# A change to a kernel

A Trainium2 kernel in raw Bass. Each change is traced through the code before it is run; then its result is given, and at the end why.

## The inputs

From the reference program:

~~~python
kernel_name = 'mk_cond_resid_d2_seqx_r2_b5b44a'
~~~

The reference program's inputs, by name, type and shape:

~~~text
x: float32 [8, 1024, 512]
cond_2048: float32 [8, 1024]
L0_cond_q_weight: float32 [512, 512]
L0_cond_k_weight: float32 [512, 512]
L0_cond_v_weight: float32 [512, 512]
L0_cond_w_weight: float32 [512, 512]
L0_cond_u_weight: float32 [512, 512]
L1_cond_W_in: float32 [2048, 512]
L1_cond_W_conv: float32 [1024, 1, 4]
L1_cond_b_conv: float32 [1024]
L1_cond_ln_g: float32 [1024]
L1_cond_ln_b: float32 [1024]
L1_cond_W_xproj: float32 [48, 1024]
L1_cond_W_dt: float32 [16, 16]
L1_cond_b_dt: float32 [16]
L1_cond_A_log: float32 [16]
L1_cond_D: float32 [1024]
L1_cond_W_out: float32 [512, 1024]
~~~

## The kernel

This version passes the check below. Parts that the changes do not touch are left out, as marked.

~~~python
from collections import deque
from contextlib import ExitStack
from itertools import count
import numpy as np
import concourse.bass as bass
from concourse import mybir
F32 = mybir.dt.float32
F32R = mybir.dt.float32r
BF16 = mybir.dt.bfloat16
ACT = mybir.ActivationFunctionType
ALU = mybir.AluOpType
AX = mybir.AxisListType
P = 128
HID = 512
HEADS = 16
DH = HID // HEADS
GH = P // DH
GROUPS = HEADS // GH
# ... lines 19 to 29 left out
UNIT = 8
HALVES = (slice(0, BANK), slice(BANK, 2 * BANK))
# ... lines 32 to 39 left out
class Plan:
# ... lines 41 to 44 left out
    def put(self, piece, signals=()):
        assert piece not in self.place, piece
        self.place[piece] = len(self.pieces)
        self.pieces.append(piece)
        for name, by in signals:
            if name not in self.sems:
                self.sems[name] = self.ctx.enter_context(self.nc.semaphore(f"{self.name}_{name}"))
                self.counts[name] = ([], [])
            at, value = self.counts[name]
            value.append((value[-1] if value else 0) + by)
            at.append(self.place[piece])
    def carry(self, name, sem, value):
        self.sems[name], self.counts[name] = sem, ([-1], [value])
    def before(self, name, piece):
        if name not in self.counts:
            return 0
        at, value = self.counts[name]
        n = bisect_left(at, self.place[piece])
        return value[n - 1] if n else 0
# ... lines 64 to 69 left out
class Waits:
    def __init__(self, engine):
        self.engine, self.met = engine, {}
    def wait_ge(self, sem, value):
        if value > 0 and value > self.met.get(sem.name, 0):
            self.met[sem.name] = value
            self.engine.wait_ge(sem, value)
LOAD_AHEAD = 8
PE_LATE = 0.2
class Order:
    ENGINES = ("PE", "ACT", "DVE", "POOL", "SP")
    def __init__(self, plan, banks, lag):
        self.plan, self.lag = plan, lag
        self.now = dict.fromkeys(self.ENGINES, 0.0)
        self.free = dict.fromkeys(range(banks), 0.0)
        self.done, self.lanes, self.step = {}, [], -1
        self.warm, self.last = None, {"DVE": deque(maxlen=12), "ACT": deque(maxlen=12)}
        self.port, self.open, self.before, self.late = {"DVE": 0.0, "POOL": 0.0}, None, None, None
# ... lines 88 to 91 left out
        for item in items:
# ... lines 93 to 97 left out
    def ready(self, item):
        at = 0.0
        for piece in item["after"]:
            if piece not in self.done:
                return None
            engine, end = self.done[piece]
# ... lines 104 to 159 left out
        self.plan.warm[piece] = m, max(seen)[1] if seen else None
        self.plan.put(piece)
        self.now["PE"] = self.free[m] = start + took
    def place(self, item, engine, start):
        plan, piece, group = self.plan, item["piece"], item["group"]
# ... lines 165 to 168 left out
        plan.put(piece, [(name.format(m=m), by) for name, by in item["signals"]])
        end = start + item["took"]
# ... lines 171 to 188 left out
def item(engine, took, piece, after=(), signals=(), take=None, group=None, give=False, lands=0.0, step=None, port=False,
         hot=False):
    return {"engine": engine, "took": took, "piece": piece, "after": after, "signals": signals, "take": take,
            "group": group, "give": give, "lands": lands, "step": step, "due": 0.0, "side": False,
            "port": port, "hot": hot}
# ... lines 194 to 199 left out
def attention_plan(plan, B, TT, NQ):
    plan.bank = {}
    order = Order(plan, 8, (0.2, 0.2))
    EXP, SIDE = (0, 1, 2, 3), (2, 3, 4, 5)
    U, n_steps = B * GROUPS, NQ * TT
# ... lines 205 to 208 left out
        out, put = lane()
# ... lines 210 to 221 left out
    def normalise_batch(b):
        out, put = lane()
        for tt in range(TT):
            s = tt % 2
            if b:
                old = ("nb_nrm", b, tt - 2) if tt > 1 else ("sb_st", b, TT - 2 + tt)
                put("SP", 0.6, ("nb_ld", b, tt), (old,), [(f"ld_xn{s}", 16)], lands=3.0)
                put("POOL", 1.3, ("nb_mul", b, tt), (("nb_ld", b, tt),), [("pool_n", 1)])
            old = ("nb_tr", b, tt - 1) if tt else ("nb_tr", b - 1, TT - 1)
            put("ACT", 0.8, ("nb_nrm", b, tt), (("nb_mul", b, tt), ("sb_r", b)) * (b > 0) + ((old,) if b or tt else ()),
                [("act_n", 1)])
            g = ("nb_tr", b, tt)
            put("PE", 0.5, g, (("nb_nrm", b, tt),), [("pe_m{m}", 1)], take=SIDE, group=g)
            put("ACT", 0.6, ("nb_ev", b, tt), (g,) + ((("pm", b * GROUPS - 1, 2 * NQ - 1, HT - 1),) if b else ()),
                [("act_m{m}", 1)], group=g, give=True)
        return out
    def make_values(b):
        out, put = lane()
        put("SP", 0.6, ("mv_row", b), (("mv_o", b - 1, TT - 1),) if b else (("nb_ev", 0, TT - 1),),
            [("ld_vrow", 16)], lands=3.0)
        first = () if b else (("pm", 0, 2 * NQ - 1, HT - 1),)
        used = tuple(("C", b * GROUPS - 2 - k, n_steps - 1) for k in range(3)) if b else ()
        used += (("sk_tr", b - 1, TT - 1),) if b else ()
        for tt in range(TT):
            g = ("mv", b, tt)
            for it in range(HT):
                put("PE", 0.88, ("mv_mm", b, tt, it), first + tuple(("nb_ev", b, t) for t in range(tt + 1)),
                    [("pe_m{m}", 1)] if it == HT - 1 else [], take=SIDE if it == 0 else None, group=g)
            put("DVE", 0.9, ("mv_o", b, tt), (("mv_mm", b, tt, HT - 1), ("mv_row", b)) + used, [("dve_v", 1), ("dve_m{m}", 1)],
                group=g, give=True)
        return out
    def skip_path(b):
        out, put = lane()
        for tt in range(TT):
            s = tt % 2
            old = ("sk_st", b, tt - 2) if tt > 1 else ("sk_st", b - 1, TT - 2 + tt)
            put("SP", 0.6, ("sk_ld", b, tt), (old,) if b or tt > 1 else (), [(f"ld_sk{s}", 16)], lands=3.0)
            g = ("sk_tr", b, tt)
            put("PE", 0.5, g, (("mv_o", b, TT - 1),), [("pe_m{m}", 1)], take=SIDE, group=g)
            old = ("sk_mm", b, tt - 1, HT - 1) if tt else ("sk_mm", b - 1, TT - 1, HT - 1)
            put("ACT", 0.6, ("sk_c", b, tt), (g,) + ((old,) if b or tt else ()), [("act_m{m}", 1)], group=g, give=True)
            g = ("sk", b, tt)
            for it in range(HT):
                put("PE", 0.88, ("sk_mm", b, tt, it), (("sk_c", b, tt), ("sw", b, 1, HT - 1)),
                    [("pe_m{m}", 1)] if it == HT - 1 else [], take=SIDE if it == 0 else None, group=g)
            put("DVE", 0.7, ("sk_o", b, tt), (("sk_mm", b, tt, HT - 1), ("sk_ld", b, tt)), [("dve_m{m}", 1)], group=g, give=True)
            put("SP", 0.6, ("sk_st", b, tt), (("sk_o", b, tt),), [(f"st_xs{s}", 16)], lands=4.0)
        return out
    def scale_weights(b, n):
        out, put = lane()
        last = ("f_mm", "sk_mm")[n]
        put("SP", 1.2, ("sw_ld", b, n), (("sw", b - 1, n, HT - 1), (last, b - 1, TT - 1, HT - 1)) if b else (),
            [(f"ld_row{n}", 16), (f"ld_wwu{n}", 16)], lands=6.0)
        for ot in range(HT):
            put("POOL", 1.3, ("sw", b, n, ot), (("sw_ld", b, n),), [("pool_w", 1)])
        return out
    def finish_batch(b):
        out, put = lane()
        for tt in range(TT):
            s = tt % 2
            old = ((kind, b, tt - 2) if tt > 1 else (kind, b - 1, TT - 2 + tt) for kind in ("f_st", "f_tr"))
            put("SP", 0.6, ("f_ld", b, tt), (("sk_st", b, tt),) + (tuple(old) if b or tt > 1 else ()), [(f"ld_xf{s}", 16)],
                lands=3.0)
            g = ("f", b, tt)
            for it in range(HT):
                put("PE", 0.88, ("f_mm", b, tt, it), (("D", (b + 1) * GROUPS - 1, NQ - 1), ("sw", b, 0, HT - 1)),
                    [("pe_m{m}", 1)] if it == HT - 1 else [], take=SIDE if it == 0 else None, group=g)
            put("DVE", 0.7, ("f_add", b, tt), (("f_mm", b, tt, HT - 1), ("f_ld", b, tt)), [("dve_m{m}", 1)], group=g, give=True)
            put("SP", 0.6, ("f_st", b, tt), (("f_add", b, tt),), [(f"st_x2{s}", 16)], lands=4.0)
            g = ("f_tr", b, tt)
            put("PE", 0.5, g, (("f_add", b, tt),), [("pe_m{m}", 1)], take=SIDE, group=g)
            old = ("f_sT", b, tt - 1) if tt else ("f_sT", b - 1, TT - 1)
            put("ACT", 0.6, ("f_c", b, tt), (g,) + ((old,) if b or tt else ()), [("act_m{m}", 1)], group=g, give=True)
            put("SP", 0.6, ("f_sT", b, tt), (("f_c", b, tt),), [("st_x2T", 16)], lands=4.0)
        return out
    def project(u):
        out, put = lane()
        put("SP", 1.2, ("wqk", u), (("pm", u - 1, 2 * NQ - 1, HT - 1),) if u else (), [("ld_wqk0", 16), ("ld_wqk1", 16)], lands=4.0)
        for k in range(2 * NQ):
            g = ("pm", u, k)
            for it in range(HT):
                put("PE", 0.88, ("pm", u, k, it), (("wqk", u),) + tuple(("nb_ev", u // GROUPS, t) for t in range(TT)),
                    [("pe_m{m}", 1)] if it == HT - 1 else [], take=SIDE if it == 0 else None, group=g)
            old = ("cat", u, k - 2) if k > 1 else ("cat", u - 1, 2 * NQ - 2 + k)
            put("ACT", 0.6, ("hi", u, k), (("pm", u, k, HT - 1),) + (((*old, 0), (*old, 1)) if u or k > 1 else ()),
                [("act_hi", 1)])
            put("DVE", 0.76, ("lo", u, k), (("hi", u, k),), [("dve_m{m}", 1)], group=g, give=True)
            for part, engine in enumerate(("SP", "ACT")):
                put(engine, 3.3, ("cat", u, k, part), (("lo", u, k),) + ((("S", u - 2, n_steps - 1, GH - 1),) if u > 1 else ()),
                    [(f"ld_hat{k}{part}", 96)], lands=3.0)
        return out
    def maxima(u):
        out, put = lane()
        for j in range(GH * n_steps):
            g = ("mx", u, j)
            _, _, qc, kc = score_tile(j, TT, NQ)
# ... lines 318 to 324 stand in the diff
        put("DVE", 0.3, ("ml", u), (("mh", u),), [("dve_m{m}", 1)], group=g, give=True)
        put("SP", 1.2, ("mst", u), (("ml", u),) + ((("S", u - 2, n_steps - 1, GH - 1),) if u > 1 else ()),
            [(f"ld_mrow{u % 2}", 32)], lands=4.0)
        return out
    def attend(u):
        out, put_ = lane()
        b, g = divmod(u, GROUPS)
        def put(t, *a, **k):
            put_(*a, **k)
            out[-1]["due"] = u * n_steps + t - 1.0
        for n in range(n_steps + 3):
            if n < n_steps:
# ... lines 337 to 340 left out
                else:
                    v = u * n_steps + n - 2
                    v -= 2 if v % TT == 0 else 0
                    last = ("N", v // n_steps, v % n_steps // TT) if v % TT == TT - 1 else None
                    old = lambda h: (("C", v // n_steps, v % n_steps), last or ("A", v // n_steps, v % n_steps, h)) if v >= 0 else ()
                for h in range(GH):
                    s = ("S", u, n, h)
                    put(n, "PE", 0.24, s, (("mst", u),) if n == 0 else (), [("pe_m{m}", 1)], take=EXP, group=s,
                        step=u * n_steps + n)
                    put(n, "ACT", 0.6, ("E", u, n, h), (s,) + old(h), [("act_m{m}", 1)], group=s, give=True)
            if 0 < n <= n_steps:
                k = n - 1
                c, kt = divmod(k, TT)
                put(n - 0.5, "PE", 1.0, ("C", u, k), tuple(("E", u, k, h) for h in range(GH)) + (("mv_o", b, TT - 1),),
                    [("pe_av", 1)], take=(6 + (u * NQ + c) % 2,) if kt == 0 else None, group=("av", u, c))
                if 0 < kt < TT - 1:
                    for h in range(GH):
                        put(n - 0.5, "POOL", 1.28, ("A", u, k, h), (("E", u, k, h),) + (
                            (("C", u, k - 1),) if kt == 1 else (("A", u, k - 1, h),)), [("pool_acc", 1)])
            if n and n % TT == 0:
                c = n // TT - 1
                g = ("N", u, c)
                put(n, "PE", 1.95, g, tuple(("A", u, c * TT + TT - 2, h) for h in range(GH)), [("pe_m{m}", 1)], take=SIDE, group=g)
# ... lines 364 to 369 left out
    for items in (normalise_batch(0), make_values(0), project(0), maxima(0)):
# ... lines 371 to 375 left out
    order.lane(whole)
    for u in range(U):
# ... lines 378 to 398 stand in the diff
    def __init__(self, nc, ctx, d, ident, ones32, B, S):
        self.d, self.ident, self.ones32 = d, ident, ones32
        self.B, self.TT, self.QC = B, S // P, min(BANK, S)
# ... lines 402 to 405 left out
        TT, QC, NQ = self.TT, self.QC, self.NQ
# ... lines 407 to 419 left out
        self.mx2 = sb("mx2", [P, GH * TT, NQ])
        self.mx = sb("mx", [P, GH * TT])
        self.mrow = sb("mrow", [GH * TT, 2, P], F32R)
# ... lines 423 to 425 left out
        self.acc = sb("acc", [P, 2, GH, QC])
# ... lines 427 to 431 left out
        self.rows = sbs("rows", [B, 3, HID])
        setup.close()
        self.qhat = sb("qhat", [P, 2, GH, S], F32R)
        self.khat = sb("khat", [P, 2, GH, S], F32R)
        self.prob = sb("prob", [P, 2 * GH, QC])
# ... lines 437 to 442 left out
        self.plan = Plan(nc, ctx, "a")
        attention_plan(self.plan, B, TT, NQ)
        self.sem = self.plan.sems
# ... lines 446 to 457 left out
    def empty(self, w, m, piece):
        for name in (f"act_m{m}", f"dve_m{m}"):
            w.wait_ge(self.sem.get(name), self.plan.before(name, piece))
# ... lines 461 to 471 left out
        plan, sem = self.plan, self.sem
        c, n = divmod(k, 2)
        s, to = u % 2, (self.qhat, self.khat)[n]
# ... lines 475 to 485 left out
        B, TT, plan, sem = self.B, self.TT, self.plan, self.sem
# ... lines 487 to 501 left out
        d, sem, w = self.d, self.sem, Waits(sp)
# ... lines 503 to 514 left out
    def sync(self, sp):
        d, sem, plan, w, TT, QC = self.d, self.sem, self.plan, Waits(sp), self.TT, self.QC
        tiles = lambda a: a.rearrange("(t p) o -> p t o", p=P)
        for p in plan.pieces:
            kind, *at = p
            if kind == "sb_row":
                b, = at
                w.wait_ge(sem["s_pool"], TT)
                w.wait_ge(sem["pool_n"], plan.before("pool_n", p))
# ... lines 524 to 541 left out
            elif kind == "mv_row":
                b, = at
                w.wait_ge(sem["dve_v"], plan.before("dve_v", p))
                if b == 0:
                    w.wait_ge(sem["s_dve"], 6)
                    sp.dma_start(d["rows"], self.rows[:, :, :]).then_inc(sem["st_rows"], 16)
                    w.wait_ge(sem["st_rows"], 16)
                sp.dma_start(self.brow[:, 1, :], d["rows"][b, 0].partition_broadcast(P)).then_inc(sem["ld_vrow"], 16)
            elif kind == "sw_ld":
                b, n = at
                w.wait_ge(sem["pool_w"], plan.before("pool_w", p))
                sp.dma_start(self.brow[:, 2 + n, :], d["rows"][b, 1 + n].partition_broadcast(P)).then_inc(
# ... lines 554 to 557 left out
            elif kind == "sk_ld":
                b, tt = at
                s = tt % 2
                w.wait_ge(sem[f"st_xs{s}"], plan.before(f"st_xs{s}", p))
# ... lines 562 to 576 left out
            elif kind == "f_st":
# ... lines 578 to 580 left out
                sp.dma_start(d["x2"][b, tt * P:(tt + 1) * P, :], self.xf[:, s, :]).then_inc(sem[f"st_x2{s}"], 16)
# ... lines 582 to 608 left out
        sem, w, B = self.sem, Waits(pe), self.B
# ... lines 610 to 627 left out
    def tensor(self, pe):
        sem, plan, w, TT, QC = self.sem, self.plan, Waits(pe), self.TT, self.QC
        ident, bank = self.ident, self.bank
        w.wait_ge(sem["s_dve"], 5)
        for p in plan.pieces:
# ... lines 633 to 708 left out
            elif kind == "mt":
                u, = at
                m = plan.bank[p]
                w.wait_ge(sem["dve_mx"], plan.after("dve_mx", ("mxr", u)))
                self.empty(w, m, p)
                pe.transpose(bank[m][0:GH * TT, 0:P], self.mx[:, :], ident[:, :]).then_inc(sem[f"pe_m{m}"], 1)
# ... lines 715 to 725 left out
            elif kind == "C":
# ... lines 727 to 732 left out
                for h in range(GH):
                    self.of_bank(w, "act", ("S", u, n, h), ("E", u, n, h))
                    of = self.acc[:, a, h, :] if kt == 0 else self.prob[:, (n % 2) * GH + h, :]
                    mm = pe.matmul(bank[6 + a][h * DH:(h + 1) * DH, 0:QC], self.value(b, kt, g)[:, h * DH:(h + 1) * DH],
                                   of, start=kt == 0, stop=kt == TT - 1)
# ... lines 738 to 753 left out
    def scalar_setup(self, act):
        sem, w = self.sem, Waits(act)
# ... lines 756 to 768 left out
        for j in range(3):
            w.wait_ge(sem["s_dve"], (3, 4, 5)[j])
            act.activation(self.rows[:, j, :], self.rows[:, j, :], ACT.Sqrt).then_inc(sem["s_act"], 1)
    def scalar(self, act):
        sem, plan, w, TT, QC, bank = self.sem, self.plan, Waits(act), self.TT, self.QC, self.bank
        w.wait_ge(sem["x_dve"], 2 * TT + 3)
        for p in plan.pieces:
# ... lines 776 to 810 left out
            elif kind == "f_c":
# ... lines 812 to 814 left out
                w.wait_ge(sem["st_x2T"], plan.before("st_x2T", p))
# ... lines 816 to 829 left out
            elif kind == "mh":
# ... lines 831 to 836 left out
                act.activation(self.mrow[:, 0, :], bank[m][0:GH * TT, 0:P], ACT.Copy, scale=-1.0).then_inc(
# ... lines 838 to 862 left out
            elif kind == "R":
# ... lines 864 to 866 left out
                w.wait_ge(sem.get("dve_norm"), plan.before("dve_norm", p))
                act.activation(self.rsum[:, :], bank[m][:, 0:QC], ACT.Copy).then_inc(sem[f"act_m{m}"], 1)
    def vector_setup(self, dve):
        sem, w, B, TT = self.sem, Waits(dve), self.B, self.TT
# ... lines 871 to 888 left out
        for j in range(3):
            w.wait_ge(sem["s_pe"], 2 + j)
            dve.tensor_scalar(self.rows[:, j, :], self.misc[(j + 1) % 2][0:B, :], EPS_DEMOD, None, ALU.add).then_inc(
                sem["s_dve"], 1)
        w.wait_ge(sem["s_act"], 10)
        dve.reciprocal(self.rows[:, :, :], self.rows[:, :, :]).then_inc(sem["x_dve"], 1)
        w.wait_ge(sem["ld_s2"], 16)
        w.wait_ge(sem["x_dve"], 2 * TT + 4)
        dve.tensor_tensor(self.rows[:, 0, :], self.rows[:, 0, :], self.s2row[:, :], ALU.mult).then_inc(sem["s_dve"], 1)
    def vector(self, dve):
        sem, plan, w, TT, QC, bank = self.sem, self.plan, Waits(dve), self.TT, self.QC, self.bank
        for p in plan.pieces:
# ... lines 901 to 956 left out
            elif kind == "mr":
                u, j = at
                m = plan.bank["mx", u, j]
                h, qt, _, c = score_tile(j, TT, self.NQ)
                self.of_bank(w, "pe", ("mx", u, j), ("mx", u, j))
                w.wait_ge(sem.get("dve_mx"), plan.before("dve_mx", p))
                dve.tensor_reduce(self.mx2[:, h * TT + qt, c:c + 1], bank[m][:, 0:QC], AX.X, ALU.max).then_inc(
                    sem[f"dve_m{m}"], 1)
            elif kind == "mxr":
# ... lines 966 to 970 left out
                dve.tensor_reduce(self.mx[:, :], self.mx2[:, :, :], AX.X, ALU.max).then_inc(sem["dve_mx"], 1)
# ... lines 972 to 994 left out
        sem, w = self.sem, Waits(pool)
# ... lines 996 to 999 left out
    def gpsimd(self, pool):
        sem, plan, w, TT = self.sem, self.plan, Waits(pool), self.TT
# ... lines 1002 to 1004 left out
        for p in plan.pieces:
# ... lines 1006 to 1019 left out
            elif kind == "A":
# ... lines 1021 to 1028 left out
                pool.tensor_tensor(self.acc[:, a, h, :], self.acc[:, a, h, :], self.prob[:, (n % 2) * GH + h, :],
                                   ALU.add).then_inc(sem["pool_acc"], 1)
LAST_ROOMS = (6,), (0, 1, 2, 3, 4, 5), (7,)
PARTS, EARLY = 4, 6
# ... lines 1033 to 1039 stand in the diff
def room_before(i, b, room, NCH, B):
    if i == NCH - 1:
        at = LAST_ROOMS[room].index(b)
# ... lines 1043 to 1047 left out
def scan_plan(plan, B, NCH, TOK):
    HB, HC = B // 2, TOK // 2
    plan.bank, plan.pace, plan.diag = {}, {}, []
# ... lines 1051 to 1054 left out
    def expand(i, some):
        done = lambda k: (("out", (i - 1) * TOK + WIDE * k + WIDE - 4),) if i else ()
        return [item("POOL", 1.27, ("ex", i, WIDE * k // HC, k % (HC // WIDE)), (("d3", i),) + done(k), [("pool_ex", 1)], port=True)
                for k in some]
    def prepare():
        out = []
        put = lambda *a, **k: out.append(item(*a, **k))
# ... lines 1062 to 1072 left out
        put("DVE", 1.0, ("g0",), tuple(("f_mm", tt, HT - 1) for tt in range(NCH)), [("dve_set", 1)])
        return out
    def outputs(tiles):
        out = []
        put = lambda *a, **k: out.append(item(*a, **k))
        for tt in tiles:
            s = tt % 2
            put("SP", 0.6, ("f_ld", tt), (("f_st", tt - 2), ("f_tr", tt - 2)) if tt > 1 else (), [(f"ld_xf{s}", 16)], lands=3.0)
# ... lines 1081 to 1091 left out
    def convolve(i, banks, halves=range(2)):
        out = []
        put = lambda *a, **k: out.append(item(*a, **k))
        read = lambda i, hb, ct: (("cm", i, hb, ct, TAPS - 1) if by_matmul(i, hb, ct) else ("tap", i, hb, ct, TAPS - 2),)
        for hb in halves:
            old = (i - 1 + hb, 1 - hb)
            was = lambda *piece: (piece,) if i or hb else ()
            turned = (("f_sT", i),) if hb else ()
            put("SP", 2.0 if i or hb else 0.1, ("lx", i, hb), was("xr", *old, CT - 1, HT - 1) + turned, [("ld_x2T", 16 * HT)],
                lands=5.0 if i or hb else 0.1)
# ... lines 1102 to 1161 left out
    def rows(i, banks):
        out = []
        put = lambda *a, **k: out.append(item(*a, **k))
        for hb in range(2):
            old = (i - 1 + hb, 1 - hb)
            was = lambda *piece: (piece,) if i or hb else ()
            for bb in range(HB + 1):
                if bb < HB:
# ... lines 1170 to 1174 left out
                    for half in range(2):
                        put("POOL", 1.27, ("a3", i, hb, bb, half), (("a2", i, hb, bb, half),) + (
                            (("sdx", i, hb, bb - 1),) if bb else was("sdx", *old, HB - 1)), [("pool_x", 1)], port=True)
# ... lines 1178 to 1180 left out
                    put("SP", 0.55, ("sdx", i, hb, bb), (("a3", i, hb, bb, 1),), [("st_dx", 16)], lands=4.0)
                if bb:
                    bb -= 1
                    put("ACT", 1.06, ("hi", i, hb, bb), (("a2", i, hb, bb, 1),) + (
                        (("shi", i, hb, bb - 2), ("lo", i, hb, bb - 2, 1)) if bb > 1 else was("shi", *old, HB - 2 + bb)),
                        [("act_hi", 1)])
                    put("ACT", 1.06, ("sq", i, hb, bb), (("a2", i, hb, bb, 1),) + was("nmul", *old), [("act_sq", 1)])
                    put("SP", 0.55, ("shi", i, hb, bb), (("hi", i, hb, bb),), [(f"st_xhi{bb % 2}", 16)], lands=4.0)
                    put("SP", 0.55, ("slo", i, hb, bb), (("lo", i, hb, bb, 1),), [(f"st_xlo{bb}", 16)], lands=4.0)
# ... lines 1190 to 1200 left out
    def gates():
        out = []
        put = lambda *a, **k: out.append(item(*a, **k))
        for b in range(B):
            was = lambda *piece: (piece,) if b else ()
            put("SP", 0.6, ("lz", b), was("zm", b - 1, 1, HT - 1), [("ld_gx0", 16)], lands=7.0)
            for half in range(2):
# ... lines 1208 to 1211 left out
                put("ACT", 0.6, ("zo", b, half), (("zm", b, half, HT - 1),) + was("sz", b - 1), [("act_m{m}", 1)], group=g, give=True)
            put("SP", 0.6, ("sz", b), (("zo", b, 1),), [("st_z", 16)], lands=4.0)
        return out
    def back():
        out = []
# ... lines 1217 to 1229 stand in the diff
                ("yo", 2): (("xr", i, 1, CT - 1, HT - 1),)}
        def gate_rows(b):
            had = room_before(i, b, room, NCH, B)
            put("SP", 0.6, ("fg", i, b, room), (("gm", *had, 1, HT - 1, room),) if had else (("zm", B - 1, 1, HT - 1),), [(f"ld_gx{room}", 16)], lands=7.0)
        for n in range(len(batches) + 1):
            if n < len(batches):
                b = batches[n]
                had = room_before(i, b, room, NCH, B)
                was = lambda kind, *at, end=None: ((kind, *had, *at, room) + (() if end is None else (end,)),) if had else ()
                if not final and n == 0:
                    gate_rows(b)
                if not final:
                    for half in range(2):
                        g = ("gm", i, b, half, room)
                        for it in range(HT):
                            put("PE", 0.88, ("gm", i, b, half, it, room), (("fg", i, b, room),),
                                [("pe_m{m}", 1)] if it == HT - 1 else [], take=banks if it == 0 else None, group=g)
# ... lines 1247 to 1257 stand in the diff
                for half in range(2):
                    put("POOL", 1.27, ("fs", i, b, room, half), (("fy", i, b, room, half), gate), [(f"pool_y{room}", 1)],
                        port=True)
            if not final and n == 0 and len(batches) > 1:
                gate_rows(batches[1])
            if n:
# ... lines 1264 to 1270 stand in the diff
                    g = ("yt", i, b, half, room)
                    put("PE", 0.45, g, (("fs", i, b, room, 1),), [("pe_m{m}", 1)], take=banks, group=g)
                    put("ACT", 0.6, ("yo", i, b, half, room), (g,) + (was("om", CT - 1) or once.get(("yo", room), ())),
                        [("act_m{m}", 1)], group=g, give=True)
                g = ("om", i, b, room)
                for ct in range(CT):
                    put("PE", 0.88, ("om", i, b, ct, room), (("yo", i, b, ct // 4, room),),
# ... lines 1278 to 1284 stand in the diff
        def put(t, engine, took, piece, after, signals, **k):
            out.append(item(engine, took, piece, after, signals, **k))
            out[-1]["due"] = t - 3.0
        def load(n):
            i = n * UNIT // TOK
            rows = tuple((kind, i, hb, bb) for kind in ("shi", "slo") for hb in range(2) for bb in range(HB))
            put(n * UNIT - 12.0, "SP", 2.2, ("lu", n), (rows if n * UNIT % TOK == 0 else ()) + (
                (("x", (n - 1) * UNIT - 2),) if n > 1 else (("rest",),)), [(f"ld_sx{n % 2}", 64)], lands=5.0)
            out[-1]["due"], out[-1]["side"] = n * UNIT - LOAD_AHEAD, True
        def x_of(t):
            put(t - 3.0, "PE", 0.45, ("x", t), (("lu", t // UNIT),) + ((("q", t - 1),) if t else ()), [("pe_xps", 1)], hot=True)
# ... lines 1296 to 1298 left out
        for t in range(last):
# ... lines 1300 to 1305 left out
            if t % 4 == 3:
                n, slot = t // UNIT, t % UNIT // 4
# ... lines 1308 to 1312 left out
                if slot:
                    put(t, "ACT", 0.6, ("ysb", n), (("out", t - 3),) + ((("sty", n - 2),) if n > 1 else ()), [("act_m{m}", 1)],
                        group=("y", n), give=True)
                    put(t, "SP", 2.3, ("sty", n), (("ysb", n),), [(f"st_y{n % 2}", 64)], lands=4.0)
                    out[-1]["due"], out[-1]["side"] = t + 3.0, True
            n = (t + 2) // UNIT + 2
            if (t + 2) % UNIT == UNIT - 1 and n < last // UNIT:
# ... lines 1320 to 1348 left out
    for room, some in enumerate(LAST_ROOMS):
# ... lines 1350 to 1352 left out
class Scan:
    def __init__(self, nc, ctx, d, ident, B, S, first):
        self.d, self.ident, self.B, self.first = d, ident, B, first
        self.TOK = P
        self.NCH, self.HB, self.HC = S // P, B // 2, P // 2
        TOK, HB, HC = self.TOK, self.HB, self.HC
# ... lines 1359 to 1394 left out
        self.dx = sb("dx", [P, DIN])
# ... lines 1396 to 1405 left out
        self.sx = sb("sx", [P, 2, UNIT // 2, BANK], F32R)
# ... lines 1407 to 1419 left out
        self.room = (
            {"y": y_t[:, :], "dx": dx_t[:, :], "sg": sg[:, :], "ygT": ygT[:, :, :], "x2": x2_t[:, :],
             "x2T": x2T_t[:, :, :]},
            {"y": xhi[:, 0, :], "dx": self.dx[:, :], "ygT": xhi[:, 1, :].rearrange("p (a q) -> p a q", a=CT),
             "x2": cv[:, 0:HID]},
            {"y": xr[:, 0:DIN], "dx": sg[:, :], "ygT": self.x2T[:, 0:2, :, :].rearrange("p a b q -> p (a b) q"),
             "x2": cv[:, HID:2 * HID]})
        self.gate = [self.xn[:, b, :] if b < HB else flat(self.xc[:, 2 * (b - HB):2 * (b - HB) + 2, :, :]) for b in range(B)]
        self.plan = Plan(nc, ctx, "s")
# ... lines 1429 to 1431 left out
        self.sem = self.plan.sems
# ... lines 1433 to 1438 left out
    def empty(self, w, m, piece):
        for name in (f"act_m{m}", f"dve_m{m}"):
            w.wait_ge(self.sem.get(name), self.plan.before(name, piece))
        place = self.plan.place
        for p in self.plan.given.get(m, ()):
            if p[0] == "silu" and place[p] < place[piece]:
                w.wait_ge(self.sem["act_silu"], self.plan.after("act_silu", p))
# ... lines 1446 to 1453 stand in the diff
        if by_matmul(i, hb, ct):
            self.of_bank(w, "pe", ("cm", i, hb, ct), ("cm", i, hb, ct, TAPS - 1))
# ... lines 1456 to 1461 left out
    def dve_signals(self, p):
        kind, at = p[0], p[1:]
        banks = {"oo": ("om", *at), "pjo": ("pj", *at)}
        return (f"dve_m{self.plan.bank[banks[kind]]}",) if kind == "oo" else ({
# ... lines 1466 to 1469 left out
        plan = self.first.plan
        for name in plan.counts:
            w.wait_ge(self.first.sem[name], plan.total(name))
    def sync(self, sp):
        d, sem, plan, w, B, TOK, HB = self.d, self.sem, self.plan, Waits(sp), self.B, self.TOK, self.HB
# ... lines 1475 to 1488 left out
        for p in plan.pieces:
# ... lines 1490 to 1503 left out
            elif kind == "sdx":
                i, hb, bb = at
                w.wait_ge(sem["pool_x"], plan.after("pool_x", ("a3", i, hb, bb, 1)))
                sp.dma_start(d["dx"][hb * HB + bb, i * TOK:(i + 1) * TOK, :], self.dx[:, :]).then_inc(sem["st_dx"], 16)
# ... lines 1508 to 1517 left out
            elif kind == "lu":
                n, = at
                i, s, t0 = n * UNIT // TOK, n % 2, n * UNIT
# ... lines 1521 to 1524 left out
                if n > 1:
                    w.wait_ge(sem["pe_xps"], plan.after("pe_xps", ("x", (n - 1) * UNIT - 2)))
                else:
                    w.wait_ge(sem["dve_set"], plan.after("dve_set", ("rest",)))
                for j in range(4):
                    part, half = divmod(j, 2)
                    sp.dma_start(self.sx[32 * j:32 * j + 2 * B, s, :, :].bitcast(F32),
                                 d["xhl"][:, :, t0:t0 + UNIT, half * BANK:(half + 1) * BANK].rearrange(
                                     "h b (w u) c -> u (h b) w c", u=2)[part].bitcast(F32)).then_inc(sem[f"ld_sx{s}"], 16)
            elif kind == "sty":
# ... lines 1535 to 1537 left out
                for u in range(2):
                    for half in range(2):
                        j = 2 * u + half
                        sp.dma_start(d["y"][:, n * UNIT:(n + 1) * UNIT, half * BANK:(half + 1) * BANK].rearrange(
# ... lines 1542 to 1549 left out
            elif kind == "sz":
                b, = at
                for half in range(2):
                    self.of_bank(w, "act", ("zm", b, half), ("zo", b, half))
                sp.dma_start(d["z"][b], self.room[0]["sg"]).then_inc(sem["st_z"], 16)
            elif kind == "bz":
                b, = at
                i = self.NCH - 1
                w.wait_ge(sem["st_z"], plan.total("st_z"))
# ... lines 1559 to 1566 stand in the diff
                if tt > 1:
                    w.wait_ge(sem[f"st_x2{s}"], plan.after(f"st_x2{s}", ("f_st", tt - 2)))
                    self.of_bank(w, "pe", ("f_tr", tt - 2), ("f_tr", tt - 2))
                sp.dma_start(self.first.xf[:, s, :], d["xs"][B - 1, tt * P:(tt + 1) * P, :]).then_inc(sem[f"ld_xf{s}"], 16)
            elif kind == "f_st":
# ... lines 1572 to 1574 left out
                sp.dma_start(d["x2"][B - 1, tt * P:(tt + 1) * P, :], self.first.xf[:, s, :]).then_inc(sem[f"st_x2{s}"], 16)
# ... lines 1576 to 1584 left out
            elif kind == "fg":
                i, b, rm = at
                had = room_before(i, b, rm, self.NCH, B)
                last = ("gm", *had, 1, rm) if had else ("zm", B - 1, 1)
                self.of_bank(w, "pe", last, (*last[:-1], HT - 1, rm) if had else (*last, HT - 1))
                sp.dma_start(self.room[rm]["x2T"][:, :, :], d["x2T"][:, b, i * TOK:(i + 1) * TOK].rearrange(
# ... lines 1591 to 1597 stand in the diff
                if rm == 1 and not had:
# ... lines 1599 to 1609 stand in the diff
                if had:
                    self.of_bank(w, "pe", ("yt", *had, 1, rm), ("yt", *had, 1, rm))
                elif rm == 1:
                    for bb in (HB - 2, HB - 1):
                        w.wait_ge(sem[f"st_xhi{bb % 2}"], plan.after(f"st_xhi{bb % 2}", ("shi", i, 1, bb)))
                    w.wait_ge(sem["pool_lo"], plan.after("pool_lo", ("lo", i, 1, HB - 1, 1)))
# ... lines 1616 to 1637 stand in the diff
        sem, plan, w, B, TOK, HB = self.sem, self.plan, Waits(pe), self.B, self.TOK, self.HB
        bank, ident = self.bank, self.ident
        self.begin(w)
        w.wait_ge(sem["ld_win"], 16)
        for p in plan.pieces:
# ... lines 1643 to 1732 left out
            elif kind == "x":
# ... lines 1734 to 1739 left out
                for j in range(4):
                    part, half = divmod(j, 2)
                    of = slice(32 * j, 32 * (j + 1))
# ... lines 1743 to 1799 left out
    def scalar(self, act):
        sem, plan, w, B, HB, TOK = self.sem, self.plan, Waits(act), self.B, self.HB, self.TOK
# ... lines 1802 to 1805 left out
        for p in plan.pieces:
# ... lines 1807 to 1820 left out
            elif kind == "f_c":
# ... lines 1822 to 1824 left out
                w.wait_ge(sem["st_x2T"], plan.before("st_x2T", p))
# ... lines 1826 to 1866 left out
            elif kind == "silu":
# ... lines 1868 to 1871 left out
                of = self.cv[:, ct % 2, :, :]
                if by_matmul(i, hb, ct):
                    of = bank[plan.bank["cm", i, hb, ct]][:, :].rearrange("p (b q) -> p b q", b=HB)
# ... lines 1875 to 1890 left out
            elif kind == "sv":
                i, hb, bb = at
                w.wait_ge(sem["dve_bn"], plan.after("dve_bn", ("mu", i, hb)))
                w.wait_ge(sem["act_sq"], plan.before("act_sq", p))
# ... lines 1895 to 1908 left out
            elif kind == "hi":
                i, hb, bb = at
                w.wait_ge(sem["pool_x"], plan.after("pool_x", ("a2", i, hb, bb, 1)))
                w.wait_ge(sem[f"st_xhi{bb % 2}"], plan.before(f"st_xhi{bb % 2}", p))
# ... lines 1913 to 1916 left out
            elif kind == "sq":
# ... lines 1918 to 1920 left out
                w.wait_ge(sem["act_sq"], plan.before("act_sq", p))
# ... lines 1922 to 1927 left out
            elif kind == "pa":
# ... lines 1929 to 1931 left out
                w.wait_ge(sem.get("dve_par"), plan.before("dve_par", p))
# ... lines 1933 to 1936 left out
            elif kind == "ysb":
                n, = at
                m = n % 2
                w.wait_ge(sem["pe_y"], plan.after("pe_y", ("out", (n + 1) * UNIT - 4)))
                if n > 1:
                    w.wait_ge(sem[f"st_y{m}"], plan.after(f"st_y{m}", ("sty", n - 2)))
# ... lines 1943 to 1954 left out
            elif kind == "zo":
# ... lines 1956 to 1958 left out
                if b:
                    w.wait_ge(sem["st_z"], plan.after("st_z", ("sz", b - 1)))
# ... lines 1961 to 1973 left out
    def vector(self, dve):
        sem, plan, w, TOK, HB = self.sem, self.plan, Waits(dve), self.TOK, self.HB
# ... lines 1976 to 1980 left out
        for p in plan.pieces:
# ... lines 1982 to 2035 left out
            elif kind == "tap":
# ... lines 2037 to 2039 left out
                w.wait_ge(sem["dve_tap"], plan.before("dve_tap", p))
# ... lines 2041 to 2140 left out
            elif kind == "oo":
# ... lines 2142 to 2144 left out
                w.wait_ge(sem[f"ld_x2{rm}"], plan.after(f"ld_x2{rm}", ("fx", i, b, rm)))
                x2 = self.room[rm]["x2"]
                dve.tensor_tensor(x2[:, :], bank[m][:, :], x2[:, :], ALU.add).then_inc(sem[f"dve_m{m}"], 1)
    def gpsimd(self, pool):
        sem, plan, w, HB = self.sem, self.plan, Waits(pool), self.HB
# ... lines 2150 to 2152 left out
        for p in plan.pieces:
# ... lines 2154 to 2179 left out
            elif kind == "a3":
# ... lines 2181 to 2183 left out
                w.wait_ge(sem["st_dx"], plan.before("st_dx", p))
                self.pace(w, p)
                pool.tensor_tensor(self.dx[:, part], self.xn[:, bb, part], self.affine[:, 2, part], ALU.mult).then_inc(
# ... lines 2187 to 2196 left out
            elif kind == "fy":
                i, b, rm, half = at
                y, part = self.room[rm]["y"], HALVES[half]
                w.wait_ge(sem[f"ld_y{rm}"], plan.after(f"ld_y{rm}", ("fdy", i, b, rm)))
                w.wait_ge(sem[f"ld_dx{rm}"], plan.after(f"ld_dx{rm}", ("fdx", i, b, rm)))
                self.pace(w, p)
                pool.tensor_tensor(y[:, part], y[:, part], self.room[rm]["dx"][:, part], ALU.add).then_inc(
                    sem[f"pool_y{rm}"], 1)
            elif kind == "fs":
                i, b, rm, half = at
                y, part, final = self.room[rm]["y"], HALVES[half], i == self.NCH - 1
                gate = self.gate[b] if final else self.room[rm]["sg"]
                if final:
                    w.wait_ge(sem["ld_z"], plan.after("ld_z", ("bz", b)))
                else:
                    self.of_bank(w, "act", ("gm", i, b, half, rm), ("go", i, b, half, rm))
                w.wait_ge(sem[f"pool_y{rm}"], plan.after(f"pool_y{rm}", ("fy", i, b, rm, half)))
                self.pace(w, p)
                pool.tensor_tensor(y[:, part], y[:, part], gate[:, part], ALU.mult).then_inc(sem[f"pool_y{rm}"], 1)
def program(nc, d, dims):
    B, S = dims["B"], dims["S"]
    ctx = ExitStack()
    with ctx:
# ... lines 2220 to 2224 left out
        with nc.Block() as block:
            @block.tensor
            def _(pe):
# ... lines 2228 to 2232 left out
            def _(act):
# ... lines 2234 to 2237 left out
            def _(dve):
# ... lines 2239 to 2243 left out
            def _(pool):
# ... lines 2245 to 2253 left out
            def _(sp):
# ... lines 2255 to 2266 left out
    B, S = x.shape[:2]
# ... lines 2268 to 2292 left out
~~~

## The check

Each version is built for the chip and then run in the instruction-level simulator with its race detector on. The run must end, and the outputs must be finite and agree with the reference within bounds. A version can fail by a data race, a semaphore race, a deadlock, NaN or inf, wrong values, a read of memory that it has not written, or a refusal by the build. The simulator fills memory that was never written with NaN and refuses most reads of bytes that still belong to an earlier tile.

## Change 1, to the kernel above

~~~diff
--- before.py
+++ after.py
@@ -318,7 +318,7 @@
             put("PE", 0.24, g, tuple(("cat", u, k, part) for k in (2 * qc, 2 * kc + 1) for part in range(2)),
                 [("pe_m{m}", 1)], take=SIDE, group=g)
             put("DVE", 0.69, ("mr", u, j), (g,), [("dve_m{m}", 1)], group=g, give=True)
-        put("DVE", 0.15, ("mxr", u), (("mr", u, GH * n_steps - 1),) + ((("mt", u - 1),) if u else ()), [("dve_mx", 1)])
+        put("DVE", 1.9, ("mxr", u), (("mr", u, GH * n_steps - 1),) + ((("mt", u - 1),) if u else ()), [("dve_mx", 1)])
         g = ("mt", u)
         put("PE", 0.2, g, (("mxr", u),), [("pe_m{m}", 1)], take=SIDE, group=g)
         put("ACT", 0.3, ("mh", u), (g,) + ((("mst", u - 1),) if u else ()), [("act_mh", 1)])
@@ -378,21 +378,21 @@
         b, g = divmod(u, GROUPS)
         side = lambda items, first, last: order.lane(items, u * n_steps + first * n_steps, u * n_steps + last * n_steps)
         if u + 1 < U:
-            side(project(u + 1), -0.1, 0.15)
-            side(maxima(u + 1), 0.07, 0.87)
+            side(project(u + 1), -0.15, 0.15)
+            side(maxima(u + 1), 0.1, 0.89)
         if g == 0:
-            side(finish_batch(b - 1), 0.1, 1.4) if b else side(scale_weights(0, 1), 0.1, 0.9)
+            side(finish_batch(b - 1), 0.1, 1.6) if b else side(scale_weights(0, 1), 0.1, 0.9)
         if g == 0 and b + 1 < B:
             side(statistics(b + 1), 0.2, 1.6)
         if g == 1:
-            side(skip_path(b), 0.45, 1.85)
-            side(scale_weights(b, 0), 0.4, 0.9)
+            side(skip_path(b), 0.45, 1.7)
+            side(scale_weights(b, 0), 0.3, 0.9)
         if g == GROUPS - 2 and b + 1 < B:
-            side(normalise_batch(b + 1), 0.25, 0.8)
+            side(normalise_batch(b + 1), 0.1, 0.8)
         if g == GROUPS - 1 and b + 1 < B:
             side(scale_weights(b + 1, 1), 0.0, 0.5)
         if g == GROUPS - 1 and b + 1 < B:
-            side(make_values(b + 1), -0.05, 1.0)
+            side(make_values(b + 1), -0.05, 0.9)
     order.run()
     assert not order.lanes
 class Attention:
@@ -1033,7 +1033,7 @@
 def last_rows(b, TOK):
     h, some = divmod(b, 8 // PARTS)
     n = TOK // PARTS
-    return [(slice(n * k, n * k + n), PARTS * some + k, slice(n * h, n * h + n)) for k in range(PARTS)]
+    return range(PARTS * some, PARTS * (some + 1)), slice(n * h, n * h + n)
 PACE_LATE = 24
 def by_matmul(i, hb, ct):
     return ct in ((2,5) if i == 1 else ())
@@ -1217,13 +1217,12 @@
         i = NCH - 1
         for b in range(B):
             free = ("pj", i, 1, HB - 1, 1) if b >= HB else ("slo", i, 1, b)
-            out.append(item("SP", 1.1, ("bz", b), (free, ("sz", B - 1)), [("ld_z", 16 * PARTS)], lands=5.0))
+            out.append(item("SP", 1.1, ("bz", b), (free, ("sz", B - 1)), [("ld_z", 16)], lands=5.0))
         return out
     def finish(i, banks, room, batches):
         out = []
         put = lambda *a, **k: out.append(item(*a, **k))
         batches, final = list(batches), i == NCH - 1
-        parts = PARTS if final else 1
         once = {("fdx", 1): (("sdx", i, 1, HB - 1),), ("fdy", 1): (("shi", i, 1, HB - 2), ("shi", i, 1, HB - 1), ("lo", i, 1, HB - 1, 1)),
                 ("fx", 1): (("silu", i, 1, CT - 1),), ("fdx", 2): (("fs", i - 1, B - 1, 0, 1),),
                 ("fdy", 2): (("tap", i, 1, CT - 1, TAPS - 2), ("cv", i, 1, CT - 1)), ("fx", 2): (("silu", i, 1, CT - 1),),
@@ -1247,11 +1246,11 @@
                         put("ACT", 0.6, ("go", i, b, half, room), (("gm", i, b, half, HT - 1, room),) + (was("fs", end=1) or (("sz", B - 1),)),
                             [("act_m{m}", 1)], group=g, give=True)
                 gate = ("bz", b) if final else ("go", i, b, 1, room)
-                put("SP", 0.6, ("fdx", i, b, room), tuple(("sdx", i, c // HB, c % HB) for c in ([c for _, c, _ in last_rows(b, TOK)] if final else (b,))) + (
-                    was("fy", end=1) or once.get(("fdx", room), ())), [(f"ld_dx{room}", 16 * parts)], lands=4.0)
+                put("SP", 0.6, ("fdx", i, b, room), tuple(("sdx", i, c // HB, c % HB) for c in (last_rows(b, TOK)[0] if final else (b,))) + (
+                    was("fy", end=1) or once.get(("fdx", room), ())), [(f"ld_dx{room}", 16)], lands=4.0)
                 put("SP", 0.6, ("fdy", i, b, room), tuple(
-                    ("sty", (i * TOK + (last_rows(b, TOK)[0][2].stop if final else TOK)) // UNIT - k) for k in (1, 2)) + (
-                    was("yt", 1) or once.get(("fdy", room), ())), [(f"ld_y{room}", 16 * parts)], lands=5.0)
+                    ("sty", (i * TOK + (last_rows(b, TOK)[1].stop if final else TOK)) // UNIT - k) for k in (1, 2)) + (
+                    was("yt", 1) or once.get(("fdy", room), ())), [(f"ld_y{room}", 16)], lands=5.0)
                 for half in range(2):
                     put("POOL", 1.27, ("fy", i, b, room, half), (("fdx", i, b, room), ("fdy", i, b, room)),
                         [(f"pool_y{room}", 1)], port=True)
@@ -1264,7 +1263,7 @@
                 b = batches[n - 1]
                 had = room_before(i, b, room, NCH, B)
                 was = lambda kind, *at: ((kind, *had, *at, room),) if had else ()
-                put("SP", 0.6, ("fx", i, b, room), was("ost") or once.get(("fx", room), ()), [(f"ld_x2{room}", 16 * parts)], lands=4.5)
+                put("SP", 0.6, ("fx", i, b, room), was("ost") or once.get(("fx", room), ()), [(f"ld_x2{room}", 16)], lands=4.5)
                 if not final and n + 1 < len(batches):
                     gate_rows(batches[n + 1])
                 for half in range(2):
@@ -1278,7 +1277,7 @@
                         [("pe_m{m}", 1)] if ct == CT - 1 else [], take=banks if ct == 0 else None, group=g)
                 put("DVE", 0.7, ("oo", i, b, room), (("om", i, b, CT - 1, room), ("fx", i, b, room)),
                     [("dve_m{m}", 1)], group=g, give=True)
-                put("SP", 0.6, ("ost", i, b, room), (("oo", i, b, room),), [(f"st_out{room}", 16 * parts)], lands=4.0)
+                put("SP", 0.6, ("ost", i, b, room), (("oo", i, b, room),), [(f"st_out{room}", 16)], lands=4.0)
         return out
     def steps():
         out = []
@@ -1446,8 +1445,9 @@
     def rows_of(self, i, b):
         TOK = self.TOK
         if i < self.NCH - 1:
-            return [(slice(0, P), b, slice(i * TOK, (i + 1) * TOK))]
-        return [(rows, c, slice(i * TOK + some.start, i * TOK + some.stop)) for rows, c, some in last_rows(b, TOK)]
+            return range(b, b + 1), slice(i * TOK, (i + 1) * TOK)
+        of, some = last_rows(b, TOK)
+        return of, slice(i * TOK + some.start, i * TOK + some.stop)
     def diag_of(self, i, hb, ct):
         return self.plan.diag.index((i, hb, ct)) % 2
     def convolved(self, w, i, hb, ct):
@@ -1559,8 +1559,8 @@
                 self.of_bank(w, "pe", ("pj", i, 1, HB - 1), ("pj", i, 1, HB - 1, 1))
                 if b < HB:
                     w.wait_ge(sem[f"st_xlo{b}"], plan.after(f"st_xlo{b}", ("slo", i, 1, b)))
-                for rows, c, some in last_rows(b, TOK):
-                    sp.dma_start(self.gate[b][rows], d["z"][c, some, :]).then_inc(sem["ld_z"], 16)
+                of, some = last_rows(b, TOK)
+                sp.dma_start(self.gate[b], d["z"][of.start:of.stop, some, :]).then_inc(sem["ld_z"], 16)
             elif kind == "f_ld":
                 tt, = at
                 s = tt % 2
@@ -1591,7 +1591,8 @@
                     "(t p) q -> p t q", p=P)).then_inc(sem[f"ld_gx{rm}"], 16)
             elif kind == "fdx":
                 i, b, rm = at
-                for _, c, _ in self.rows_of(i, b):
+                of, some = self.rows_of(i, b)
+                for c in of:
                     w.wait_ge(sem["st_dx"], plan.after("st_dx", ("sdx", i, c // HB, c % HB)))
                 w.wait_ge(sem.get(f"pool_y{rm}"), plan.before(f"pool_y{rm}", p))
                 had = room_before(i, b, rm, self.NCH, B)
@@ -1599,11 +1600,10 @@
                     w.wait_ge(sem["st_dx"], plan.after("st_dx", ("sdx", i, 1, HB - 1)))
                 if rm == 2 and not had:
                     w.wait_ge(sem["pool_y0"], plan.after("pool_y0", ("fs", i - 1, B - 1, 0, 1)))
-                for rows, c, some in self.rows_of(i, b):
-                    sp.dma_start(self.room[rm]["dx"][rows], d["dx"][c, some, :]).then_inc(sem[f"ld_dx{rm}"], 16)
+                sp.dma_start(self.room[rm]["dx"], d["dx"][of.start:of.stop, some, :]).then_inc(sem[f"ld_dx{rm}"], 16)
             elif kind == "fdy":
                 i, b, rm = at
-                end = self.rows_of(i, b)[0][2].stop // UNIT
+                end = self.rows_of(i, b)[1].stop // UNIT
                 for n in (end - 2, end - 1):
                     w.wait_ge(sem[f"st_y{n % 2}"], plan.after(f"st_y{n % 2}", ("sty", n)))
                 had = room_before(i, b, rm, self.NCH, B)
@@ -1616,22 +1616,22 @@
                 elif rm == 2:
                     w.wait_ge(sem["dve_tap"], plan.after("dve_tap", ("tap", i, 1, CT - 1, TAPS - 2)))
                     w.wait_ge(sem["act_halo"], plan.after("act_halo", ("cv", i, 1, CT - 1)))
-                for rows, c, some in self.rows_of(i, b):
-                    sp.dma_start(self.room[rm]["y"][rows], d["y"][c, some, :]).then_inc(sem[f"ld_y{rm}"], 16)
+                of, some = self.rows_of(i, b)
+                sp.dma_start(self.room[rm]["y"], d["y"][of.start:of.stop, some, :]).then_inc(sem[f"ld_y{rm}"], 16)
             elif kind == "fx":
                 i, b, rm = at
                 w.wait_ge(sem[f"st_out{rm}"], plan.before(f"st_out{rm}", p))
-                if any(c == B - 1 for _, c, _ in self.rows_of(i, b)):
+                if B - 1 in self.rows_of(i, b)[0]:
                     w.wait_ge(sem[f"st_x2{i % 2}"], plan.after(f"st_x2{i % 2}", ("f_st", i)))
                 if rm:
                     w.wait_ge(sem["act_silu"], plan.after("act_silu", ("silu", i, 1, CT - 1)))
-                for rows, c, some in self.rows_of(i, b):
-                    sp.dma_start(self.room[rm]["x2"][rows], d["x2"][c, some, :]).then_inc(sem[f"ld_x2{rm}"], 16)
+                of, some = self.rows_of(i, b)
+                sp.dma_start(self.room[rm]["x2"], d["x2"][of.start:of.stop, some, :]).then_inc(sem[f"ld_x2{rm}"], 16)
             elif kind == "ost":
                 i, b, rm = at
                 self.of_bank(w, "dve", ("om", i, b, rm), ("oo", i, b, rm))
-                for rows, c, some in self.rows_of(i, b):
-                    sp.dma_start(d["out"][c, some, :], self.room[rm]["x2"][rows]).then_inc(sem[f"st_out{rm}"], 16)
+                of, some = self.rows_of(i, b)
+                sp.dma_start(d["out"][of.start:of.stop, some, :], self.room[rm]["x2"]).then_inc(sem[f"st_out{rm}"], 16)
         for rm in range(len(LAST_ROOMS)):
             w.wait_ge(sem[f"st_out{rm}"], plan.total(f"st_out{rm}"))
     def tensor(self, pe):
~~~

### Trace

1. Inventory, in diff order.
 - `mxr` planned cost 0.15 to 1.9 on DVE; the signal stays `dve_mx` +1.
 - Lane windows move for `project`, `maxima`, `finish_batch`, `skip_path`, `scale_weights(b, 0)`, `normalise_batch`, `make_values`. Piece order and `take=SIDE` banks may change.
 - `last_rows` returns (range of batches, token slice) instead of four triples.
 - `bz`: `ld_z` 64 to 16 per piece.
 - `finish`: `parts` is gone; `fdx`, `fdy`, `fx`, `ost` signal 16 on `ld_dx`, `ld_y`, `ld_x2`, `st_out`.
 - `rows_of` returns a pair.
 - `sync`: each loop of DMAs becomes one DMA with a 3-D DRAM side.

2. Row mapping. Is the same token put on the same partition? `PARTS` = 4, TOK = 128, n = 32.
 - b=0: divmod(0, 2) = (0, 0). Old: k=0 rows 0:32 from batch 0 tokens 0:32, up to k=3 rows 96:128 from batch 3. New: range(0, 4), slice(0, 32). Row-major order of [4, 32] gives partition 32k+t, the same place.
 - b=3: (1, 1). Old: batches 4..7, tokens 32:64. New: range(4, 8), slice(32, 64).
 - b=7: (3, 1). Range(4, 8), slice(96, 128). Equal to the old form.
 The store uses the same pairing, so load and store agree.

3. Ordinary chunks. `rows_of` gives `range(b, b + 1)` and the chunk slice, so the DRAM view is [1, 128, w] against a [128, w] tile. The data is the same 128 rows as `d["dx"][b, chunk, :]`. The element counts match; w is 1024 for dx, y and z, and 512 for x2.

4. Could the builder refuse [4, 32, w] against [128, w]? The SBUF side keeps dim 0 as partitions stepping one row, and no later dim crosses partitions. `self.gate[b]` is `self.xn[:, b, :]` or a flattened `xc` piece, and the room tiles are already sliced views such as `dx_t[:, :]` and `xhi[:, 0, :]`. So the hardware restriction in the Trainium skill's DMA page, that an SBUF side must not step partitions in a later dim, is met. The DRAM side has three dims with a contiguous last one, about 128 row runs, far below 65,535 descriptors per engine. Whether the builder demands equal ranks is not printed, and the Trainium skill does not say. This remains the main legality uncertainty; no shown line refuses it. Slowest dim 4 may cut the engine count, which is a matter of speed.

5. Semaphore sums. `ld_z`: the plan adds 16 per `bz`, and the code issues one `then_inc(sem["ld_z"], 16)`. After bz 0 it is 16, after bz 3 it is 64, after bz 7 it is 128. `fs` waits `plan.after("ld_z", ("bz", b))`, which takes the new values. `ld_dx`, `ld_y`, `ld_x2` and `st_out` each have 16 planned and 16 issued, final chunk or not. The closing `plan.total(f"st_out{rm}")` counts the same pieces. No wait is left at a 64-per-piece value, as every printed one is computed from the plan.

6. Can `ld_z` be met by different increments? `bz` b+1 may be in flight while `fs` b waits for 16(b+1), and the DMA page warns that DMAs sharing a semaphore can mix their counts. The old code had the same shape, with four DMAs per piece and no SP wait between them. The new code puts fewer DMAs in flight per step, so the sharing is not widened in number. How many engines each uses may differ, which leaves a small residual rather than a traced fault. For `ld_dx{rm}`, the next load of a room waits `plan.before(f"pool_y{rm}", p)`, and `fy` waited for the prior load. That pair is separated.

7. Waits before the merged loads.
 - `fdx`: `for c in of` waits `sdx` for each batch, at b=0 c=0..3 and at b=7 c=4..7. `some` is not overwritten by the loop, so the DMA uses the right slice.
 - `fdy`: `self.rows_of(i, b)[1].stop // UNIT`. With final chunk start T, b=0 gives T/8+4, so it waits sty at T/8+2 and T/8+3; b=7 gives T/8+16. The two parities of `st_y` cover every earlier store. The plan side uses `last_rows(b, TOK)[1].stop` for the same numbers.
 - `fx`: `B - 1 in self.rows_of(i, b)[0]`. With B=8 that is true for odd b at the end and only b=7 otherwise, as before.
 - `bz`: `pj`, `slo` and `st_z` waits are all kept.

8. DRAM overlap. `fdy` in the last chunk reads batches c..c+3 at 32 tokens while `sty` may store later tokens. Bytes are disjoint. Would the detector treat the strided view as one interval? `sty` itself stores `d["y"][:, n * UNIT:...]` across batches beside whole-chunk reads of one batch in the passing code, and these would already clash under intervals. Nothing new arises.

9. Leftover names. `parts` was used in the four `put` lines, all rewritten. The three-tuple form was used in `bz`, `fdx`, `fdy`, `fx`, `ost` and `rows_of`, all rewritten. `TOK` is bound at the top of `sync`.

10. Plan changes, attention phase. `ready` returns None until every `after` piece is done, so a lane window cannot overtake a named dependency.
 - `finish_batch(b-1)` now ends at 1.6 and `scale_weights(b, 0)` starts at 1.3 on the same scale. `sw_ld` names `("f_mm", b-1, TT-1, HT-1)`, so the weights are not overwritten under `f_mm`.
 - `normalise_batch(b+1)` starts at 0.1 of group 2. `nb_ev` names `("pm", b*GROUPS-1, 2*NQ-1, HT-1)`, the last reader of the normalised input, and `nb_nrm` names `sb_r`.
 - `make_values(b+1)` ends sooner; `mv_o` names three C pieces and `sk_tr` of the old batch. The last group's value storage is left out; that dependency set is unchanged.
 - `project` earlier: `wqk` names the previous `pm`, and `cat` names `("S", u-2, ..)`.
 - `mxr` still needs `mr` last and `mt` u-1; its cost only moves planned times.

11. Bank reuse and deadlock. `empty` waits on `act_m{m}` and `dve_m{m}` through `plan.before`, recomputed for the new order. Engines walk one plan list and the printed waits point at earlier pieces, so a cycle needs an unlisted dependency; none is visible. Lines 364 to 375 and the body of `run` are left out, so `assert not order.lanes` cannot be replayed.

12. Weighing. No traced step yields a fault: mapping, counts and waits agree. The riskiest new access is the merged `fdy` load, closed by `for n in (end - 2, end - 1)` with its `st_y` waits. The remaining risks are the builder's view of [4, 32, w] against [128, w], and a race exposed by the reshuffled plan. The forecast is a pass.

Verdict before the run: it passes the check (chance of passing: 76 in 100).

### Result

The version failed with a semaphore race.

~~~text
SemaphoreRace: Pool (I-59190) waits for semaphore $237 s_ld_z >= 16, which can be met by SP (I-63994) (incremented it to 16) and also by SP (I-64085) (incremented it to 96): on hardware the wait may pass after either.
~~~

## Trying a fix

Pool's wait for `ld_z` >= 16 is the one in `fs` for b=0: `plan.after("ld_z", ("bz", b))` is one increment of 16. Counting six increments of 16, the SP DMA that brings it to 96 is the sixth load, likely `bz` 5. Between the loads `bz` waits for `pj`, `slo` and `st_z`, never for an earlier load or for `fs`, so that increment is ordered neither after the wait nor, across engines, surely after the first load's increments. Trace step 6 saw the sharing and dismissed it. The merged `sp.dma_start(self.gate[b], ...)` in `bz` set this off; that its shape spreads packets differently is likely, not shown. A repair must leave no uncounted increment. Counting all eight loads needs no further semaphore; the plan must then place every `bz` before any final `fs`.

~~~diff
--- before.py
+++ after.py
@@ -1246,5 +1246,5 @@
                         put("ACT", 0.6, ("go", i, b, half, room), (("gm", i, b, half, HT - 1, room),) + (was("fs", end=1) or (("sz", B - 1),)),
                             [("act_m{m}", 1)], group=g, give=True)
-                gate = ("bz", b) if final else ("go", i, b, 1, room)
+                gate = tuple(("bz", c) for c in range(B)) if final else (("go", i, b, 1, room),)
                 put("SP", 0.6, ("fdx", i, b, room), tuple(("sdx", i, c // HB, c % HB) for c in (last_rows(b, TOK)[0] if final else (b,))) + (
                     was("fy", end=1) or once.get(("fdx", room), ())), [(f"ld_dx{room}", 16)], lands=4.0)
@@ -1256,5 +1256,5 @@
                         [(f"pool_y{room}", 1)], port=True)
                 for half in range(2):
-                    put("POOL", 1.27, ("fs", i, b, room, half), (("fy", i, b, room, half), gate), [(f"pool_y{room}", 1)],
+                    put("POOL", 1.27, ("fs", i, b, room, half), (("fy", i, b, room, half),) + gate, [(f"pool_y{room}", 1)],
                         port=True)
             if not final and n == 0 and len(batches) > 1:
@@ -2208,5 +2208,5 @@
                 gate = self.gate[b] if final else self.room[rm]["sg"]
                 if final:
-                    w.wait_ge(sem["ld_z"], plan.after("ld_z", ("bz", b)))
+                    w.wait_ge(sem["ld_z"], plan.total("ld_z"))
                 else:
                     self.of_bank(w, "act", ("gm", i, b, half, rm), ("go", i, b, half, rm))
~~~

The wait becomes `ld_z` >= 128, eight loads of 16, so every increment is counted and none is left to meet it early. No `bz` depends on a final `fs`, and the new plan dependencies put all eight loads ahead of it, so SP should not block on Pool first. The merged DMAs and the windows stay. The risk is a second fault hidden by this one, in the reshuffled plan or another shared DMA semaphore; room semaphores are separated by printed waits. Chance of passing: 80 in 100.

The patched version passed the check.

The run confirms that the message is gone and that no second fault shows; the patched version was not run on a chip. The patch cures the fault. It gives up an overlap: the final `fs` for b=0 now waits for all eight loads, though it reads one. "A repair must leave no uncounted increment" is too strong: one that is ordered after the wait, or after the counted increments, is safe. The try also read only the `bz` branch: another piece that SP walks between two `bz`, such as an `fdx` with its wait on `pool_y`, could order a later load after an `fs`. The plan's order is not printed; it is the message that shows the increment to 96 was not ordered so. That the merged load set the race off is likewise inferred, since no run took the merge back alone.

## Why change 1 failed

The deciding rule is in the message and in the Trainium skill's DMA page: with two DMAs in flight on one semaphore, a wait can pass before the first has landed.

On a chip the count could fill early. If the DRAM pattern stays [4, 32, w], its slowest dimension gives 4 engines, and SP writes the other 12 at once. Two issued loads then give 24 before any data lands (not run).

The kernel before the change also shared `ld_z`, with 64 per piece. Its `bz` branch has no wait that orders one piece after another, and the plan's order is left out, so its pass does not show it safe on a chip.

The trace in hindsight. Step 6 raised the right question and closed it wrongly: "The old code had the same shape" and "the sharing is not widened in number". The first is no ordering between `bz` b and b+1, and the second counts DMAs instead of asking which increments can fill 16. The `bz` branch had no `ld_z` wait. That absence, beside `fs` waiting for 16 and the new shape of the loads, was reason enough to doubt the wait.

Step 4 was also wrong to call the slowest dimension of 4 only "a matter of speed". The old 32-row copies had slowest dimensions of 32, hence 16 engines; the merged one, if its pattern stays [4, 32, w], gets 4, so 12 of its 16 increments would carry no data. That makes early filling easier, opposite to step 6.

Step 12 named `fdy` as the riskiest access, though `st_y` waits precede it and its room's loads are separated. The riskiest was `bz`. Its "mapping, counts and waits agree" was false for the waits: the sums on `ld_z` agree, but a wait for 16 does not single out `bz` 0. The doubt in step 4 about [4, 32, w] against [128, w] did not materialise: the build accepted it, and the patched version, which keeps the merged DMAs, passed.

To carry over. When DMAs are merged and a semaphore's step per piece changes, check for each wait whether another DMA on that semaphore can be in flight. If one can, the wait is sound when its increments are counted by the wait, or are ordered after the wait, or are ordered after the increments that the wait counts. Recompute the engine count too, since on HWDGE the unused engines' increments arrive without data.
